# A change to a kernel

A Trainium2 kernel in Tile. Each change is traced through the code before it is run; then its result is given, and at the end why.

## The inputs

From the reference program:

~~~python
kernel_name = 'mk_flamingo_gated_d1_seqx_r8_0289f3'
~~~

The reference program's inputs, by name, type and shape:

~~~text
x: float32 [32, 64, 512]
ctx_4096: float32 [32, 64, 512]
fside_Bx32xSxS2_0: float32 [32, 32, 64, 64]
mask_BxSxS2_bk0: bool [32, 64, 64]
g_xattn: float32 [1]
g_ffn: float32 [1]
L0_xattn_Wq: float32 [512, 4096]
L0_xattn_Wk: float32 [512, 4096]
L0_xattn_Wv: float32 [512, 4096]
L0_xattn_Wo: float32 [4096, 512]
L0_ffn_weight: float32 [512, 512]
L0_ffn_bias: float32 [512]
L0_ffn_lora_A: float32 [3, 16, 512]
L0_ffn_lora_B: float32 [3, 512, 16]
L0_ffn_lora_start_indices: int32 [4]
~~~

## The kernel

This version passes the check below. Parts that the changes do not touch are left out, as marked.

~~~python
import math
from contextlib import ExitStack
import concourse.bass as bass
import concourse.tile as tile
from concourse import mybir
from concourse.masks import make_identity
from concourse._compat import with_exitstack
F32 = mybir.dt.float32
F32R = mybir.dt.float32r
I32 = mybir.dt.int32
U8 = mybir.dt.uint8
AF = mybir.ActivationFunctionType
ALU = mybir.AluOpType
AX = mybir.AxisListType
P = 128
D = 512
KT = D // P
H = 32
S = 64
NB = 32
NPH = 2
TP = NB * S // NPH
NCH = TP // 512
NT = TP // P
NPR = H // 2
# ... lines 26 to 28 left out
BROW = 63
EPS = 1e-5
BIG = 1e30
SCALE = 1.0 / math.sqrt(128.0)
X_TAGS = [f"x{i}" for i in range(7)]
# ... lines 34 to 40 stand in the diff
    const = ctx.enter_context(tc.tile_pool(name="const", bufs=1))
    slot = ctx.enter_context(tc.tile_pool(name="slot", bufs=1))
    wbp = ctx.enter_context(tc.tile_pool(name="wb", bufs=9))
    rwp = ctx.enter_context(tc.tile_pool(name="rw", bufs=1))
    wsp = ctx.enter_context(tc.tile_pool(name="ws", bufs=1))
    kqp = ctx.enter_context(tc.tile_pool(name="kq", bufs=2))
    rows = ctx.enter_context(tc.tile_pool(name="rows", bufs=2))
    st = ctx.enter_context(tc.tile_pool(name="st", bufs=2))
    dram = ctx.enter_context(tc.tile_pool(name="dram", bufs=1, space=bass.MemoryType.DRAM))
    psp = ctx.enter_context(tc.tile_pool(name="ps", bufs=8, space=PS))
    ctx.enter_context(tc.manual_schedule())
    streams = []
    def beat():
        for g in list(streams):
            if next(g, True):
                streams.remove(g)
    def drain(g):
        if g is not None and g in streams:
            streams.remove(g)
            for _ in g:
                pass
    ident = const.tile([P, P], F32, name="ident")
# ... lines 63 to 68 stand in the diff
    def psum(name, shape=(P, 512)):
        return psp.tile(list(shape), F32, tag="ps", name=name)
    def split(raw, hi, lo, eng):
        nc.scalar.copy(hi, raw)
        eng.tensor_tensor(lo, raw, hi.bitcast(F32), ALU.subtract)
    def mm3(ps, terms, start=True, stop=True):
        n = len(terms)
        i = 0
        for (ah, al), (bh, bl) in terms:
            for a, b in ((ah, bh), (ah, bl), (al, bh)):
                nc.tensor.matmul(ps, a, b, start=start and i == 0, stop=stop and i == 3 * n - 1,
                                 skip_group_check=True)
                i += 1
    def ln_moments(xt, mv, nm):
        stats = st.tile([P, 6], F32, tag="stats", name=f"stats{nm}")
        nc.vector.bn_stats(stats, xt)
        nc.vector.bn_aggr(mv, stats)
    def ln_rstd(mv, nm, out, key, bufs=3, eng=None):
        eng = eng or nc.vector
        n = mv.shape[1]
        v = st.tile([P, n], F32, tag="v", name=f"v{nm}", bufs=3)
        y = st.tile([P, n], F32, tag="y" if bufs == 3 else "yf", name=f"y{nm}", bufs=bufs)
        a = st.tile([P, n], F32, tag="a", name=f"a{nm}", bufs=3)
        eng.tensor_scalar(v, mv[:, :, 1], EPS, None, ALU.add)
        yield
        eng.tensor_scalar(y.bitcast(I32), v.bitcast(I32), -0.5, float(0x5F3759DF), ALU.mult, ALU.add)
        yield
        eng.tensor_scalar(v, v, -0.5, None, ALU.mult)
        for it in range(3):
            yield
            eng.tensor_tensor(a, y, y, ALU.mult)
            yield
            eng.tensor_tensor(a, a, v, ALU.mult)
# ... lines 102 to 104 left out
            eng.tensor_tensor(y, y, a, ALU.mult)
        out[key] = y
    def ln_apply(xn, xt, mv, y, t):
        nc.vector.tensor_scalar(xn, xt, mv[:, t, 0:1], y[:, t:t + 1], ALU.subtract, ALU.mult)
    def transposes(xn, nm):
        ps = psum(f"tp{nm}", (P, KT, P))
        for kt in range(KT):
            nc.tensor.transpose(ps[:, kt, :], xn[:, kt * P:(kt + 1) * P], ident)
        return ps
# ... lines 114 to 116 left out
        for kt in range(2):
            split(raw[kt], hi[kt], lo[kt], eng)
        return list(zip(hi, lo))
    def act_block(q, raw, tags, nm, eng):
        t = big(tags[ORDER.index(q)], [P, 2, 2, 512], F32R, f"{nm}{q}")
        return act_split(raw, [t[:, 0, kt] for kt in range(2)], [t[:, 1, kt] for kt in range(2)], eng)
    def sum_blocks(f, tags, nm, eng, out):
        b11, b21, b12, b22 = parts(f)
        t2 = [rows.tile([P, 512], F32, tag="row", name=f"{nm}t2_{kt}") for kt in range(2)]
        def sub(o, a, b):
            for kt in range(2):
                eng.tensor_tensor(o[kt], a[kt], b[kt], ALU.subtract)
# ... lines 129 to 143 left out
    def steps(todo, eng):
        def cast(k):
            if k < len(todo) and todo[k] and todo[k][0] == "split":
                nc.scalar.copy(todo[k][2](), todo[k][1])
        cast(0)
        for k, x in enumerate(todo):
            if x and x[0] == "split":
                eng.tensor_tensor(x[3](), x[1], x[2]().bitcast(F32), ALU.subtract)
            elif x and x[0] == "do":
                x[1]()
            elif x:
# ... lines 155 to 157 left out
    def turned_sums(f, nm, eng, keep):
        b11, b21, b12, b22 = parts(f)
        t1 = [rows.tile([P, 512], F32, tag="row", name=f"{nm}t1_{kt}") for kt in range(2)]
        keep.update(t1=t1)
        return steps([(t1[kt], b12[kt], b11[kt], ALU.subtract) for kt in range(2)]
                     + [(b12[kt], b22[kt], b12[kt], ALU.subtract) for kt in range(2)], eng)
    def turned_blocks(f, tags, nm, eng, keep, t4, out, bias, clear):
        b11, b21, t3, b22 = parts(f)
        t1, t2 = keep["t1"], b11
        def piece(q, r, kt):
            def tile_of(hl):
                if q not in keep:
                    keep[q] = big(tags[ORDER.index(q)], [P, 2, 2, 512], F32R, f"{nm}{q}")
# ... lines 171 to 173 left out
        def both(q, r):
            return [piece(q, r, 0), piece(q, r, 1)]
# ... lines 176 to 180 left out
    def weight_steps(raw, sums, tile_of, nm, eng, out, order):
# ... lines 182 to 186 left out
        src = {"p1": a11, "p6": s2, "p7": s3, "p5": s1, "p2": a12, "p4": a22, "p3": s4}
        made = {"s1": (s1, a21, a22, ALU.add), "s2": (s2, a22, s3, ALU.subtract),
                "s3": (s3, a11, a21, ALU.subtract), "s4": (s4, a12, s2, ALU.subtract)}
        tiles, count = {}, {}
# ... lines 191 to 195 left out
        todo = []
# ... lines 197 to 208 left out
    def fetch(kind, n, tag, pieces=1):
        raw = rwp.tile([P, 1024], F32, tag=tag, name=f"raw{kind}{n}")
        w = 1024 // pieces
        for i in range(pieces):
            sl = slice(i * w, (i + 1) * w)
            nc.sync.dma_start(out=raw[:, sl], in_={"k": wk, "q": wq, "o": wo}[kind][n % NPR][:, sl])
        raw_of[kind, n] = raw
    def pair_blocks(kind, n, eng):
# ... lines 217 to 219 left out
        tiles, ws = {}, []
        def sums():
            if not ws:
                ws.append(wsp.tile([P, 1024], F32, tag="ws", name=f"ws{kind}{n}"))
            return [ws[0][:, i * 256:(i + 1) * 256] for i in range(4)]
        def src(q):
# ... lines 226 to 228 left out
        def do(*ops):
            for q in ops:
                if q[0] == "s":
                    s1, s2, s3, s4 = sums()
                    eng.tensor_tensor(*{"s1": (s1, a21, a22, ALU.add), "s2": (s2, a22, s3, ALU.subtract),
                                        "s3": (s3, a11, a21, ALU.subtract),
                                        "s4": (s4, a12, s2, ALU.subtract)}[q])
                elif q[0] == "h":
# ... lines 237 to 239 left out
                    nc.scalar.copy(t[:, 0], src(q))
                else:
                    q = q[1:]
                    t = tiles[q]
                    eng.tensor_tensor(t[:, 1], src(q), t[:, 0].bitcast(F32), ALU.subtract)
# ... lines 245 to 247 left out
    def prep(kind, n, eng, wait=0, at=0):
        for _ in range(wait if at == 0 else 0):
            yield
        do = pair_blocks(kind, n, eng)
        for k, ops in enumerate(PREP):
# ... lines 253 to 257 left out
    def prep_plain(n, eng, only=None):
        raw = raw_of[("k", n)]
        out = wt.setdefault(("k", n), {})
        for i, a in enumerate(("a11", "a12", "a21", "a22")):
# ... lines 262 to 271 left out
    def blocks_v(p, g, rot, sums, eng, order):
        raw = [pieces(r) for r in raw_of.pop(("v", p, g))]
# ... lines 274 to 279 left out
        return weight_steps(raw, sums, lambda q, nm: big(rot[(7 * g + ORDER.index(q)) % 9], [P, 2, 1024], F32R, nm),
                             f"wv{p}_{g}", eng, out, order)
    def product(ps, q, w, a, sl, first):
# ... lines 283 to 286 left out
        mm3(ps, terms, start=first)
    def unit(w, a, sl, dst, nm, carry=()):
        def add(o, i, ps):
            nc.vector.tensor_tensor(o, ps, i, ALU.add)
        px = psum(f"px{nm}")
        product(px, "p1", w, a, sl, True)
        u = dst[0, 1]
        nc.scalar.copy(u, px)
# ... lines 295 to 297 left out
        py = psum(f"py{nm}")
# ... lines 299 to 301 left out
        pv = psum(f"pv{nm}")
        product(pv, "p7", w, a, sl, True)
        add(dst[1, 1], u, pv)
        beat()
        pz = psum(f"pz{nm}")
        product(pz, "p5", w, a, sl, True)
        add(dst[1, 1], dst[1, 1], pz)
        beat()
        product(px, "p2", w, a, sl, False)
        nc.scalar.copy(dst[0, 0], px)
        beat()
        def end():
            product(pv, "p4", w, a, sl, False)
            add(dst[1, 0], u, pv)
            beat()
            product(pz, "p3", w, a, sl, False)
            add(u, u, pz)
            beat()
        return end
    def plain_half(w, b, dst, nm, j):
        ps = [psum(f"pp{nm}_{j}_{i}") for i in range(2)]
        for d in range(2):
            for i in range(2):
                mm3(ps[i], list(zip(w[f"a{i + 1}{d + 1}"], b[d + 1, j + 1])), start=d == 0)
                if d:
                    nc.scalar.copy(dst[i, j], ps[i])
                beat()
    def k_tile(g):
        return kqp.tile([P, 2, TP], F32, tag="kq", name=f"kT{g}")
    def k_dst(kt):
        return {(i, j): kt[:, i, j * 512:(j + 1) * 512] for i in range(2) for j in range(2)}
    mv2 = const.tile([P, NPH * NT, 2], F32, name="mv2")
    tg = {}
    def load_ctx(p, f, second=0):
        for j in range(NCH):
# ... lines 337 to 342 stand in the diff
        def block(q, raw, eng=nc.vector):
            t = big(tags[ORDER.index(q)], [P, 2, 2, 512], F32R, f"{nm}{q}")
            out[q] = []
            for kt in range(2):
                split(raw[kt], t[:, 0, kt], t[:, 1, kt], eng)
                out[q].append((t[:, 0, kt], t[:, 1, kt]))
                yield
        prep_plain(g, weng, ("a11",))
        yield from block("p1", b11, weng)
        prep_plain(g, weng, ("a21",))
        yield from block("p2", b21, weng)
# ... lines 354 to 356 left out
        while not gate:
            yield
        raw_of.pop(("k", g))
        fetch("k", g + 2, "r0")
        yield
        b12t = [rwp.tile([P, 2, 512], F32R, tag=f"r{2 + i}", name=f"{nm}b12{i}") for i in range(2)]
        plain[1, 2] = []
        for kt in range(2):
            split(b12[kt], b12t[0][:, kt], b12t[1][:, kt], nc.vector)
            plain[1, 2].append((b12t[0][:, kt], b12t[1][:, kt]))
            yield
        yield from block("p3", b22)
        plain[2, 2] = out["p3"]
        for a in ("a11", "a21", "a12", "a22"):
            prep_plain(g + 1, weng, (a,))
            yield
        raw_of.pop(("k", g + 1))
# ... lines 374 to 380 stand in the diff
    fetch("k", 1, "r1")
    first = {}, {}
    for _ in first_blocks(0, f, X_TAGS, "c0", nc.vector, *first):
        pass
    for nm, src in (("x", gx), ("f", gf)):
        raw = const.tile([P, 1], F32, name=f"g{nm}r")
        nc.sync.dma_start(out=raw, in_=src.partition_broadcast(P))
# ... lines 388 to 390 left out
    def adapters():
        for nm, raw in list(tg.items()):
# ... lines 393 to 411 left out
        nc.sync.dma_start(out=sti, in_=starts.partition_broadcast(P))
# ... lines 413 to 427 left out
        nc.vector.tensor_scalar(amask, cnt, target, lastrow, ALU.is_equal, ALU.add)
        yield
    adapt = adapters()
    carry = []
    def x_load(p, t, nm):
# ... lines 433 to 441 stand in the diff
        for _ in g:
            yield
            for _ in range(k - 1):
                yield
    def key_blocks(p):
        def none(*ops):
            pass
        prev, nxt = none, pair_blocks("k", p * NPR + 2, nc.gpsimd)
        nxt("hp1")
        for n in range(2, NPR + 1):
# ... lines 452 to 458 left out
            if 2 < n and n + 1 < NPR:
                fetch("k", p * NPR + n + 1, f"r{(n + 1) % 2}")
            cur("s3", "hp7")
            yield
            for ops in (("s2", "lp7", "hp6"), ("s1", "lp6", "hp5"), ("s4", "lp5", "hp2"), ("lp2",)):
                cur(*ops)
                if ops[0] == "lp2" and n + 1 < NPR:
                    nxt = pair_blocks("k", p * NPR + n + 1, nc.gpsimd)
# ... lines 467 to 470 left out
    def x_stats(p):
        mv = st.tile([P, NT, 2], F32, tag="mv", name=f"mv{p}", bufs=1)
        xt = x_load(p, 0, "xs")
        for t in range(NT):
            nx = x_load(p, t + 1, "xs") if t + 1 < NT else None
            for _ in range(3):
                yield
            ln_moments(xt, mv[:, t, :], f"x{p}_{t}")
            xt = nx
# ... lines 480 to 498 stand in the diff
        nc.sync.dma_start(out=m8, in_=mask[p])
        for _ in range(4):
            yield
        mf = rows.tile([P, NT, S], F32, tag="row", name=f"mf{p}")
        nc.vector.tensor_copy(mf.rearrange("p a b -> p (a b)"), m8)
        yield
        rv = const.tile([P, NT], F32, tag=f"rv{p}", name=f"rv{p}")
        nc.vector.tensor_reduce(rv, mf, AX.X, ALU.max)
        nc.vector.tensor_scalar(rv, rv, tg["x"], None, ALU.mult)
        yield
        madd = const.tile([P, NT, S], F32, tag="madd", name=f"madd{p}")
        nc.vector.tensor_scalar(madd, mf, -1.0, BIG, ALU.add, ALU.mult)
        masks[p] = madd, rv
    def acc_stats(p, acc):
        for t in range(NT):
            ln_moments(acc[t], mv2[:, p * NT + t, :], f"r{p}_{t}")
            yield
    def acc_rstd(p):
        for c in range(p * NCH, (p + 1) * NCH):
            yield from ln_rstd(mv2[:, c * 4:(c + 1) * 4, :], f"f{c}", rstd, c, 5)
            yield
    def stage_a(p, first, fc, res, rot, more, enter, kt0):
        xc, plain = first
        f = None
        for n in range(NPR):
            g = p * NPR + n
            if n == 0:
                sums = sum_blocks(fc, res, f"c{p}", nc.vector, xc)
                streams.append(sums)
            if n == 1:
                keys = key_blocks(p)
                streams.append(keys)
            if n == 3:
                f = [big(f"f{j}", [P, KT, 512], F32, f"xf{p}_{j}") for j in range(2)]
                t7 = big(rot[7], [P, 2, 1024], F32, f"wvr{p}_0a")
                t8 = big(rot[8], [P, 2, 1024], F32, f"wvr{p}_0b")
                fetch_v(p, 0, [t7[:, 0], t7[:, 1], t8[:, 0], t8[:, 1]])
                if more:
                    streams.append(paced(more, 2))
                xstat = x_stats(p)
                streams.append(xstat)
            if n == 5:
# ... lines 541 to 550 stand in the diff
                for i in range(2):
                    nc.sync.dma_start(out=kd[p][n][:, i, :], in_=kt[:, i, :])
            if n < 2:
                for j in range(1 if kt is kt0 else 0, 2):
                    plain_half(w, plain, k_dst(kt), f"k{g}", j)
                store()
            else:
# ... lines 558 to 571 stand in the diff
                t4 = pieces(rwp.tile([P, 1024], F32, tag="r1", name=f"x{p}t4"))
                fetch("q", p * NPR, "r0")
                bias = enter()
                streams.append(turned_blocks(f, [rot[(7 * NG + i) % 9] for i in range(7)], f"x{p}", nc.gpsimd, keep,
                                             t4, xq, bias, enter))
            for t in range(4):
                if t == 1:
                    if g + 1 < NG:
                        raw = [rwp.tile([P, 1024], F32, tag=f"r{i}", name=f"wvr{p}_{g + 1}_{i}") for i in range(4)]
                        fetch_v(p, g + 1, raw)
                        streams.append(blocks_v(p, g + 1, rot, None, nc.gpsimd, V_ORDER))
                    if g == NG - 2:
                        keep = {}
                        streams.append(turned_sums(f, f"x{p}", nc.gpsimd, keep))
                if t == 2 and g == NG - 1:
                    streams.append(prep("q", p * NPR, nc.gpsimd))
                vt = kqp.tile([P, 4, 512], F32, tag="kq", name=f"vt{p}_{g}_{t}")
                dst = {(i, j): vt[:, i * 2 + j, :] for i in range(2) for j in range(2)}
                after = unit(wt["v", p, g], xc, slice(t * P, (t + 1) * P), dst, f"v{p}_{g}_{t}", tuple(carry))
# ... lines 591 to 596 left out
        return xq
    def attention(p, res, rest):
        b = {}
        def load_k(n):
            b["k", n] = big(res[1 + n % 2], [P, 2, TP], F32, f"kB{p}_{n}")
            nc.sync.dma_start(out=b["k", n], in_=kd[p][n])
        def load_v(n):
            b["v", n] = big(res[3], [P, NT, 256], F32, f"v{p}_{n}")
            nc.sync.dma_start(out=b["v", n], in_=vd[p][n // 2][:, :, n % 2 * 256:(n % 2 + 1) * 256])
        def load_bias(n):
            for i in range(2):
                nc.sync.dma_start(out=sm[n % 2][:, i].rearrange("p a b -> p (a b)"), in_=bias[p, 2 * n + i])
        def bias_mask(n):
            for _ in range(4):
                yield
            for i in range(2):
                t = sm[n % 2][:, i]
                nc.gpsimd.tensor_tensor(t, t, masks[p][0], ALU.add)
                yield
        def bias_add(i):
# ... lines 617 to 636 stand in the diff
            cl = big(rest[1], [P, 2, TP], F32R, f"cl{p}")
            acc_t = [big(res[5 + i], [P, 4, 512], F32, f"acc{p}_{i}") for i in range(2)]
            acc.extend(acc_t[t // 4][:, t % 4, :] for t in range(NT))
# ... lines 640 to 647 stand in the diff
                for h in range(2):
                    tok = slice(t * P + h * S, t * P + (h + 1) * S)
                    nc.tensor.matmul(ps[h * S:(h + 1) * S, t, :], qT[:, i, tok], kT[:, i, tok], start=True, stop=True)
            s = sm[n % 2][:, i]
            nc.vector.scalar_tensor_tensor(s, ps, SCALE, s, ALU.mult, ALU.add)
            mx = st.tile([P, NT], F32, tag="mx", name=f"mx{p}_{n}_{i}")
# ... lines 654 to 660 stand in the diff
        def normed(n, wait):
            for _ in range(wait):
                yield
            for i in range(2):
                t = sm[n % 2][:, i]
                r = st.tile([P, NT], F32, tag="r", name=f"r{p}_{n}_{i}")
                nc.vector.tensor_reduce(r, t, AX.X, ALU.add)
                nc.vector.reciprocal(r, r)
# ... lines 669 to 692 stand in the diff
        def pv(n, cs=(0, 1)):
            drain(b["s", n])
            for c in cs:
                for i in range(2):
# ... lines 697 to 703 stand in the diff
                    beat()
            if cs[-1] == 1 and n + 1 < NPR:
                load_v(n + 1)
                if ("n", n + 1) in b:
                    drain(b["n", n + 1])
                    b["s", n + 1] = turned(n + 1)
                    next(b["s", n + 1])
                    next(b["s", n + 1])
# ... lines 712 to 718 stand in the diff
                split(raw[:, sl], t[:, 0, sl], t[:, 1, sl], nc.gpsimd)
                yield
            if n + 1 < NPR:
                fetch("o", p * NPR + n + 1, "r1")
        def oproj(n, ts=range(NT), beside=None):
            drain(ob.get(n))
            w = b["o", n]
            for t in ts:
                ps = psum(f"pa{p}_{n}_{t}")
                sl = slice(t * P, (t + 1) * P)
                mm3(ps, [((ch[:, i, sl], cl[:, i, sl]),
                          (w[:, 0, i * 512:(i + 1) * 512], w[:, 1, i * 512:(i + 1) * 512])) for i in range(2)])
                nc.vector.tensor_tensor(acc[t], ps, acc[t], ALU.add)
                if n == NPR - 1 and p < NPH - 1:
                    nc.sync.dma_start(out=x1d[t * P:(t + 1) * P, :], in_=acc[t])
                beat()
                if beside:
                    beside(t)
        ob, qT = {}, {}
# ... lines 738 to 744 stand in the diff
                streams.append(qb[n])
            def q_unit(n):
                g = p * NPR + n
# ... lines 748 to 770 stand in the diff
                for n in ns:
                    for i in range(2):
                        scores(n, i, qT[n], b["k", n])
# ... lines 774 to 797 stand in the diff
                q_unit(a)
                start_o(a - 2)
                pv(a - 2)
                q_unit(a + 1)
                oproj(a - 2)
# ... lines 803 to 823 stand in the diff
            last(lambda t: oproj(n, range(t, t + 1)), acc)
        return enter, run
    act, low, ffn_w, acc1, x1t = {}, {}, {}, [], {}
# ... lines 827 to 833 stand in the diff
        x1t[c] = big(f"f{c}", [P, 4, D], F32, f"x1t{c}")
# ... lines 835 to 845 stand in the diff
        br = raw[:, 0:512]
        nc.gpsimd.memset(br, 0.0)
        nc.sync.dma_start(out=ar, in_=la.rearrange("k p r -> p k r"))
        nc.sync.dma_start(out=br[0:NL * R, :], in_=lb)
        nc.sync.dma_start(out=br[64:64 + NL * R, :], in_=lb)
        nc.sync.dma_start(out=br[BROW:BROW + 1, :], in_=bffn.unsqueeze(0))
        a2 = wbp.tile([P, KT, P], F32R, tag="wb", name="a2")
        nc.gpsimd.memset(a2.bitcast(F32), 0.0)
        ffn_w.update(ar=ar, br=br, a2=a2)
    def ffn_weights(tags):
        wf = [big(tags[i], [P, KT, 512], F32R, f"wf{i}") for i in range(2)]
        ffn_w.update(wf=wf, tags=tags)
# ... lines 858 to 864 stand in the diff
        nc.scalar.copy(b2[1][64:P, :], br[64:P, :])
        nc.gpsimd.tensor_tensor(b2[1][0:64, :], br[0:64, :], b2[0][0:64, :].bitcast(F32), ALU.subtract)
        nc.scalar.copy(a2[:, :, 0:NL * R], ar)
        nc.gpsimd.tensor_tensor(a2[:, :, 64:64 + NL * R], ar, a2[:, :, 0:NL * R].bitcast(F32), ALU.subtract)
        ffn_w["xn"] = big(tags[6], [P, 4, D], F32, "xn")
# ... lines 870 to 872 left out
    def ffn_norm(c, t):
        mv = mv2[:, c * 4:(c + 1) * 4, :]
        if t == 0:
            act[c] = [big(ffn_w["tags"][2 + 2 * (c % 2) + i], [P, KT, 512], F32R, f"fa{c}_{i}") for i in range(2)]
        ln_apply(ffn_w["xn"][:, t, :], x1_row(c, t), mv, rstd[c], t)
    def ffn_tile(c, t):
        hi, lo = act[c]
        ps = transposes(ffn_w["xn"][:, t, :], f"f{c}_{t}")
        h = hi[:, :, t * P:(t + 1) * P]
        nc.scalar.copy(h, ps)
        nc.vector.tensor_tensor(lo[:, :, t * P:(t + 1) * P], ps, h.bitcast(F32), ALU.subtract)
    def ffn_lora(c):
        hi, lo = act[c]
        a2 = ffn_w["a2"]
        ps = psum(f"pt{c}")
        for kt in range(KT):
            nc.tensor.matmul(ps, a2[:, kt, :], hi[:, kt, :], start=kt == 0, stop=False)
            nc.tensor.matmul(ps, a2[:, kt, :], lo[:, kt, :], start=False, stop=kt == KT - 1)
        tm = frow(f"tm{c}").rearrange("p (a b) -> p a b", b=S)
        nc.vector.scalar_tensor_tensor(
            tm, ps.rearrange("p (a b) -> p a b", b=S), lastrow,
            amask[:, c * 8:(c + 1) * 8].unsqueeze(2).to_broadcast([P, 8, S]), ALU.add, ALU.mult)
        tt = kqp.tile([P, 2, 512], F32R, tag="kq", name=f"thl{c}")
        tm = tm.rearrange("p a b -> p (a b)")
        nc.scalar.copy(tt[:, 0], tm)
        nc.vector.tensor_tensor(tt[64:P, 1], tm[0:64], tt[0:64, 0].bitcast(F32), ALU.subtract)
        nc.scalar.copy(tt[0:64, 1], tm[0:64])
        low[c] = tt[:, 0], tt[:, 1]
    def ffn_out(c, t):
        hi, lo = act[c]
        wf = ffn_w["wf"]
        sl = slice(t * P, (t + 1) * P)
        ps = psum(f"pf{c}_{t}")
        mm3(ps, [((hi[:, kt, sl], lo[:, kt, sl]), (wf[0][:, kt, :], wf[1][:, kt, :])) for kt in range(KT)], stop=False)
        for i in range(2):
            nc.tensor.matmul(ps, low[c][i][:, sl], ffn_w["b2"][i], start=False, stop=i == 1, skip_group_check=True)
        xt = x1_row(c, t)
        ot = frow(f"ot{c}_{t}")
        w = D // 2 if c * 4 + t == NPH * NT - 1 else D
        for d in range(0, D, w):
            nc.vector.scalar_tensor_tensor(ot[:, d:d + w], ps[:, d:d + w], tg["f"], xt[:, d:d + w], ALU.mult, ALU.add)
            nc.sync.dma_start(out=out[c * 4 + t][:, d:d + w], in_=ot[:, d:d + w])
        beat()
    def ffn_chunk(c, beside=lambda t: None, first=True):
        more = c + 1 < NPH * NCH
# ... lines 918 to 920 left out
        for t in range(4):
            if more:
                ffn_tile(c + 1, t)
# ... lines 924 to 926 left out
            beside(t)
    rot, res = Y_TAGS, X_TAGS
    more = kt0 = None
    for p in range(NPH):
        qt = [rot[(7 * NG + i) % 9] for i in range(7)]
        rest = [t for t in rot if t not in qt]
        enter, run = attention(p, res, rest)
        xq = stage_a(p, first, f, res, rot, more, enter, kt0)
        if p < NPH - 1:
            f, gate = [], []
            first = {}, {}
# ... lines 938 to 944 stand in the diff
                streams.append(fb)
            def fill():
                nonlocal kt0
                g = (p + 1) * NPR
                kt0 = k_tile(g)
# ... lines 950 to 971 stand in the diff
                drain(weights)
                ffn_chunk(0, first=False)
            def last(o, acc):
                acc1.extend(acc)
                def moments(t):
                    ln_moments(acc[t], mv2[:, p * NT + t, :], f"r{p}_{t}")
                def rstd_of(c):
                    for _ in ln_rstd(mv2[:, c * 4:(c + 1) * 4, :], f"f{c}", rstd, c, 5, nc.gpsimd):
                        pass
                def rest_of(t):
# ... lines 982 to 984 left out
                    if t == 1:
                        rstd_of(NPH * NCH - 1)
                    if t == 3:
                        ffn_norm(3, 0)
                for t in range(NT):
                    o(t)
                    if t < 4:
                        moments(t)
                    if t == 3:
                        rstd_of(NPH * NCH - 2)
# ... lines 995 to 1001 stand in the diff
           L0_ffn_lora_start_indices):
    import numpy as np
    import concourse.bacc as bacc
    from concourse.bass_utils import run_bass_kernel_spmd
    A = np.asarray
    C = np.ascontiguousarray
    ntok = NB * S
    def pairs(w):
# ... lines 1010 to 1015 stand in the diff
        "mask": C(A(mask_BxSxS2_bk0).reshape(NPH, NT, 2, S, S).transpose(0, 2, 3, 1, 4).reshape(NPH, P, NT * S)),
        "gx": A(g_xattn),
        "gf": A(g_ffn),
        "wq": pairs(L0_xattn_Wq),
        "wk": pairs(L0_xattn_Wk),
        "wv": C(A(L0_xattn_Wv).reshape(2, 2, P, NG, 2, 512).transpose(3, 4, 0, 2, 1, 5).reshape(NG, 4, P, 1024)),
        "wo": C(A(L0_xattn_Wo).reshape(NPR, 2, P, D).transpose(0, 2, 1, 3).reshape(NPR, P, 1024)),
        "wffn": C(A(L0_ffn_weight).T.reshape(KT, P, D)),
        "bffn": A(L0_ffn_bias),
        "la": C(A(L0_ffn_lora_A).reshape(NL * R, D).T.reshape(KT, P, NL * R)),
        "lb": C(A(L0_ffn_lora_B).transpose(0, 2, 1).reshape(NL * R, D)),
        "starts": A(L0_ffn_lora_start_indices),
    }
    nc = bacc.Bacc("TRN2", target_bir_lowering=False, num_devices=1)
    args = [nc.dram_tensor(n, a.shape, mybir.dt.from_np(a.dtype), kind="ExternalInput").ap()
            for n, a in arrays.items()]
    args.append(nc.dram_tensor("out", (ntok // P, P, D), F32, kind="ExternalOutput").ap())
    with tile.TileContext(nc) as tc:
        flamingo_block(tc, *args)
    r = run_bass_kernel_spmd(nc, [arrays], core_ids=[0])
    return r.results[0]["out"].reshape(NB, S, D)
~~~

## The check

Each version is built for the chip and then run in the instruction-level simulator with its race detector on. The run must end, and the outputs must be finite and agree with the reference within bounds. A version can fail by a data race, a semaphore race, a deadlock, NaN or inf, wrong values, a read of memory that it has not written, or a refusal by the build. The simulator fills memory that was never written with NaN and refuses most reads of bytes that still belong to an earlier tile. Tile gives a tile its slot at its first write; tiles of one tag take their slots in the order in which the code first writes them, while other ready work may be reordered; a deadlock over slots is found when the kernel is built.

## Change 1, to the kernel above

~~~diff
--- before.py
+++ after.py
@@ -34,7 +34,7 @@
 Y_TAGS = [f"y{i}" for i in range(7)] + ["z0", "z1"]
 ORDER = ("p1", "p6", "p7", "p5", "p2", "p4", "p3")
 @with_exitstack
-def flamingo_block(ctx: ExitStack, tc: tile.TileContext, x, ctxT, bias, mask, gx, gf,
+def flamingo_block(ctx: ExitStack, tc: tile.TileContext, x, xT, ctxT, bias, mask, gx, gf,
                    wq, wk, wv, wo, wffn, bffn, la, lb, starts, out):
     nc = tc.nc
     PS = bass.MemoryType.PSUM
@@ -63,6 +63,7 @@
     make_identity(nc, ident)
     x1d = dram.tile([NT * P, D], F32, name="x1d")
     kd = [[dram.tile([P, 2, TP], F32, name=f"kd{p}_{n}") for n in range(NPR)] for p in range(NPH)]
+    lnd = [dram.tile([2, NT, P], F32, name=f"lnd{p}") for p in range(NPH)]
     vd = [[dram.tile([P, NT, 512], F32, name=f"vd{p}_{g}") for g in range(2 * NG)] for p in range(NPH)]
     def big(tag, shape, dt, name):
         return slot.tile(shape, dt, tag=tag, name=name)
@@ -337,6 +338,7 @@
             for kt in range(KT):
                 eng = nc.scalar if j == 0 and kt < second else nc.sync
                 eng.dma_start(out=f[j][:, kt, :], in_=ctxT[p * NCH + j, kt])
+                yield
     def first_blocks(p, f, tags, nm, weng, out, plain, gate=(True,)):
         g = p * NPR
         b11, b21, b12, b22 = parts(f)
@@ -374,7 +376,8 @@
         fetch("k", g + 3, "r1")
     f = [big(f"f{j}", [P, KT, 512], F32, f"c0_{j}") for j in range(2)]
     fetch("k", 0, "r0", 4)
-    load_ctx(0, f, 2)
+    for _ in load_ctx(0, f, 2):
+        pass
     warm = psum("warm")
     for i in range(8):
         nc.tensor.matmul(warm[:, :P], ident, ident, start=True, stop=True)
@@ -433,9 +436,6 @@
         xt = rows.tile([P, D], F32, tag="row", name=f"{nm}{p}_{t}")
         nc.sync.dma_start(out=xt, in_=x[p * NT + t])
         return xt
-    def x_turn(xt, f, p, t):
-        ps = transposes(xt, f"x{p}_{t}")
-        nc.scalar.copy(f[t // 4][:, :, (t % 4) * P:(t % 4 + 1) * P], ps)
     V_ORDER = [None] * 5 + ("s3 s3 p1 p1 s2 s2 s1 p6 p6 s1 p7 p7 s4 p5 p5 p2 p2 s4 p4 p4 p3 p3").split()
     K_ORDER = "s3 s3 p1 p1 s2 s2 s1 s1 p6 p6 p5 p5 p7 p7 p2 p2 s4 s4 p4 p4 p3 p3".split()
     def paced(g, k):
@@ -480,19 +480,26 @@
         yield
         mvx[p] = mv
         yield from ln_rstd(mv, f"x{p}", rx, p)
-    def x_turns(p, f):
+    def x_spread(p):
         mv, y = mvx[p], rx[p]
-        xt = x_load(p, 0, "xt")
-        for t in range(NT):
-            nx = x_load(p, t + 1, "xt") if t + 1 < NT else None
-            for _ in range(2):
-                yield
-            ln_apply(xt, xt, mv, y, t)
+        m, mt = [st.tile([P, 4, NT], F32, tag=f"m{i}", name=f"m{i}{p}", bufs=1) for i in range(2)]
+        for i in range(4):
+            nc.vector.tensor_copy(m[:, i], y if i % 2 else mv[:, :, 0])
+        nc.vector.transpose(mt.rearrange("p a b -> p (a b)"), m.rearrange("p a b -> p (a b)"))
+        for i in range(4):
+            nc.sync.dma_start(out=lnd[p].rearrange("s t (b q) -> b (s t) q", b=4)[i],
+                              in_=mt[i * 32:i * 32 + 2 * NT].rearrange("p a b -> p (a b)"))
+    def x_norm(p, f):
+        for j in range(NCH):
+            row = [rows.tile([P, 512], F32, tag="row", name=f"ln{p}_{j}_{i}") for i in range(2)]
+            for i in range(2):
+                nc.sync.dma_start(out=row[i], in_=lnd[p][i].rearrange("t q -> (t q)")[j * 512:(j + 1) * 512].partition_broadcast(P))
             for _ in range(3):
                 yield
-            x_turn(xt, f, p, t)
-            xt = nx
-            yield
+            for op, r in ((ALU.subtract, row[0]), (ALU.mult, row[1])):
+                for kt in range(KT):
+                    nc.vector.tensor_tensor(f[j][:, kt, :], f[j][:, kt, :], r, op)
+                    yield
     masks = {}
     def mask_stream(p):
         m8 = st.tile([P, 512], U8, tag="m8", name=f"m8{p}", bufs=1)
@@ -541,10 +548,12 @@
                 vsum = [None] + [rwp.tile([P, 1024], F32, tag=f"r{2 + i}", name=f"vs{p}_0_{i}") for i in range(2)] + [None]
                 v0 = paced(blocks_v(p, 0, rot, vsum, nc.vector, K_ORDER), 3)
                 streams.append(v0)
-            if n == 9:
+            if 6 <= n < 6 + KT:
+                for j in range(NCH):
+                    nc.sync.dma_start(out=f[j][:, n - 6, :], in_=xT[p * NCH + j, n - 6])
+            if n == 10:
                 drain(xstat)
-                xturn = x_turns(p, f)
-                streams.append(xturn)
+                x_spread(p)
             kt = kt0 if n == 0 and kt0 else k_tile(g)
             w = wt[("k", g)]
             def store(kt=kt, n=n):
@@ -558,14 +567,16 @@
                 if n == 2:
                     drain(sums)
                 carry[:] = [unit(w, xc, None, k_dst(kt), f"k{g}", tuple(carry)), store]
-        drain(xturn)
         drain(v0)
+        xnorm = paced(x_norm(p, f), 2)
+        streams.append(xnorm)
         xq = {}
         for g in range(NG):
-            if g == 1:
+            if g == 1 and p:
+                streams.append(acc_rstd(p - 1))
+            if g == 2:
+                drain(xnorm)
                 streams.append(mask_stream(p))
-                if p:
-                    streams.append(acc_rstd(p - 1))
                 if p == 0:
                     streams.append(adapt)
             if g == NG - 1:
@@ -617,20 +628,20 @@
             t = sm[0][:, i]
             nc.gpsimd.tensor_tensor(t, t, masks[p][0], ALU.add)
         def enter():
-            nonlocal pt, sm
+            nonlocal sm
             if not sm:
                 sm = [rwp.tile([P, 2, NT, S], F32, tag=f"r{2 + i}", name=f"sm{p}_{i}") for i in range(2)]
                 load_bias(0)
                 return bias_add
-            if not pt:
-                pt = big(res[0], [P, 2, NT, P], F32, f"pt{p}")
-                nc.vector.memset(pt, 0.0)
+            if not pts:
+                pts.append(big(res[0], [P, 2, NT, P], F32, f"pt{p}"))
+                nc.vector.memset(pts[0], 0.0)
                 return
             fetch("q", p * NPR + 1, "r0")
             load_k(0)
+            load_v(0)
             load_bias(1)
             load_k(1)
-            load_v(0)
         def enter_late():
             nonlocal acc_t, ch, cl
             ch = big(rest[0], [P, 2, TP], F32R, f"ch{p}")
@@ -640,8 +651,8 @@
             fetch("o", p * NPR, "r1")
             for t in range(NT):
                 nc.sync.dma_start(out=acc[t], in_=x[p * NT + t])
-        pt = acc_t = sm = ch = cl = None
-        acc = []
+        acc_t = sm = ch = cl = None
+        acc, pts = [], []
         def scores(n, i, qT, kT):
             ps = psum(f"ps{p}_{n}_{i}", (P, NT, S))
             for t in range(NT):
@@ -654,7 +665,10 @@
             nc.vector.tensor_reduce(mx, s, AX.X, ALU.max)
             nc.gpsimd.tensor_tensor(s, s, mx.unsqueeze(2).to_broadcast([P, NT, S]), ALU.subtract)
             beat()
-            streams.append(exped(s))
+            if n:
+                streams.append(exped(s))
+            else:
+                nc.scalar.activation(s, s, AF.Exp)
         def exped(s):
             nc.scalar.activation(s, s, AF.Exp)
             yield
@@ -669,24 +683,72 @@
                 nc.vector.tensor_tensor(r, r, masks[p][1], ALU.mult)
                 nc.gpsimd.tensor_tensor(t, t, r.unsqueeze(2).to_broadcast([P, NT, S]), ALU.mult)
                 yield
+        quads = [(h, qi, ki) for h in range(2) for qi in range(2) for ki in range(2)]
+        def copy(f, n, i, of, h, qi, ki):
+            src = slice(h * 64 + qi * 32, h * 64 + qi * 32 + 32)
+            dst = slice(h * 64 + ki * 32, h * 64 + ki * 32 + 32)
+            f(pts[n > NPR - 2][dst, i, :, src], of[src, :, ki * 32:(ki + 1) * 32])
+        def turn(tp, n, i):
+            nc.vector.transpose(tp.rearrange("p a b -> p (a b)"), sm[n % 2][:, i].rearrange("p a b -> p (a b)"))
         def turned(n, pace=(1, 2, 2, 3, 2, 2, 2, 2)):
             tp = []
             for i in range(2):
                 tp.append(rows.tile([P, NT, S], F32, tag="row", name=f"tp{p}_{n}_{i}"))
-                nc.vector.transpose(tp[i].rearrange("p a b -> p (a b)"), sm[n % 2][:, i].rearrange("p a b -> p (a b)"))
+                turn(tp[i], n, i)
                 yield
             if n + 2 < NPR:
                 load_bias(n + 2)
                 b["m", n + 2] = bias_mask(n + 2)
                 streams.append(b["m", n + 2])
-            todo = [(i, h, qi, ki) for i in range(2) for h in range(2) for qi in range(2) for ki in range(2)]
+            todo = [(i, q) for i in range(2) for q in quads]
             for k in pace:
-                for i, h, qi, ki in todo[:k]:
-                    src = slice(h * 64 + qi * 32, h * 64 + qi * 32 + 32)
-                    dst = slice(h * 64 + ki * 32, h * 64 + ki * 32 + 32)
-                    nc.scalar.copy(pt[dst, i, :, src], tp[i][src, :, ki * 32:(ki + 1) * 32])
+                for i, q in todo[:k]:
+                    copy(nc.scalar.copy, n, i, tp[i], *q)
                 del todo[:k]
                 yield
+        def first_turned():
+            n = 0
+            tp = rows.tile([P, NT, S], F32, tag="row", name=f"tp{p}_{n}")
+            turn(tp, n, 0)
+            yield
+            for k, q in enumerate(quads):
+                copy(nc.scalar.copy, n, 0, tp, *q)
+                copy(nc.vector.transpose, n, 1, sm[0][:, 1], *q)
+                if k % 3 == 2:
+                    yield
+            load_bias(2)
+            b["m", 2] = bias_mask(2)
+            streams.append(b["m", 2])
+        def last_turned():
+            n = NPR - 2
+            z = kqp.tile([P, 2, NT, S], F32, tag="kq", name=f"tz{p}")
+            tp = [rows.tile([P, NT, S], F32, tag="row", name=f"tp{p}_{n}_{i}") for i in range(2)]
+            pts.append(big(res[1], [P, 2, NT, P], F32, f"pz{p}"))
+            yield from normed(n, 0)
+            for i, _ in enumerate(normed(n + 1, 0)):
+                turn(tp[i], n, i)
+                yield
+            todo = [(n, i, q) for i in range(2) for q in quads]
+            def copies(k):
+                for m, i, q in todo[:k]:
+                    copy(nc.scalar.copy, m, i, tp[i] if m == n else z[:, i], *q)
+                del todo[:k]
+            for i in range(2):
+                turn(z[:, i], n + 1, i)
+                copies(3)
+                yield
+            for h in range(2):
+                nc.vector.memset(pts[1][h * S:(h + 1) * S, :, :, (1 - h) * S:(2 - h) * S], 0.0)
+                copies(3)
+                yield
+            copies(4)
+            def rest():
+                todo.extend((n + 1, i, q) for i in range(2) for q in quads)
+                while todo:
+                    copies(4)
+                    yield
+            b["s", n + 1] = rest()
+            streams.append(b["s", n + 1])
         def both(*gs):
             for g in gs:
                 yield from g
@@ -697,7 +759,7 @@
                     ps = psum(f"po{p}_{n}_{i}_{c}")
                     for t in range(4):
                         nc.tensor.matmul(ps[:, t * P:(t + 1) * P], b["v", n][:, c * 4 + t, i * P:(i + 1) * P],
-                                         pt[:, i, c * 4 + t, :], start=True, stop=True)
+                                         pts[n > NPR - 2][:, i, c * 4 + t, :], start=True, stop=True)
                     sl = slice(c * 512, (c + 1) * 512)
                     nc.scalar.copy(ch[:, i, sl], ps)
                     nc.vector.tensor_tensor(cl[:, i, sl], ps, ch[:, i, sl].bitcast(F32), ALU.subtract)
@@ -712,7 +774,7 @@
                     streams.append(b["s", n + 1])
         def prep_o(n):
             raw = raw_of.pop(("o", p * NPR + n))
-            t = big(res[4] if n < NPR - 1 else res[1], [P, 2, 1024], F32R, f"wo{p}_{n}")
+            t = big(res[2 if n == NPR - 2 else 4], [P, 2, 1024], F32R, f"wo{p}_{n}")
             b["o", n] = t
             for i in range(2):
                 sl = slice(i * 512, (i + 1) * 512)
@@ -738,7 +800,7 @@
         def start_o(n):
             ob[n] = prep_o(n)
             streams.append(ob[n])
-        def run(xq, prefetch, before_last, last_unit, fill, last, between=None):
+        def run(xq, prefetch, before_last, last_unit, fill, freed, last, between=None):
             qb = {}
             def start_q(n, *a):
                 qb[n] = prep("q", p * NPR + n, *a)
@@ -748,23 +810,20 @@
                 drain(qb.get(n))
                 if n == 0:
                     start_q(1, nc.vector, 2)
-                elif n == 1:
-                    fetch("q", g + 1, "r0")
-                    start_q(2, nc.gpsimd, 3)
                 elif n == NPR - 1:
                     before_last()
                 elif n % 2:
+                    fetch("q", g + 1, "r0")
+                else:
                     start_q(n + 1, nc.gpsimd)
-                else:
-                    fetch("q", g + 1, "r0")
                 qT[n] = kqp.tile([P, 2, TP], F32, tag="kq", name=f"qT{g}")
                 end = unit(wt[("q", g)], xq, None, k_dst(qT[n]), f"q{g}", tuple(carry))
                 carry.clear()
                 end()
-                if 1 < n < NPR - 1 and n % 2 == 0:
-                    start_q(n + 1, nc.gpsimd)
                 if n == NPR - 1:
                     last_unit()
+                elif n % 2 and n > 1:
+                    start_q(n + 1, nc.gpsimd)
             def score(*ns):
                 for n in ns:
                     drain(b.get(("m", n)))
@@ -774,24 +833,36 @@
                 for n in ns:
                     if n + 2 < NPR:
                         load_k(n + 2)
-                for k, n in enumerate(ns):
-                    b["n", n] = normed(n, 1 + 4 * k)
-                    if k or n == NPR - 1:
-                        streams.append(b["n", n])
-                    else:
-                        b["s", n] = both(b.pop(("n", n)), turned(n))
-                        streams.append(b["s", n])
+                n = ns[0]
+                if n == 0:
+                    b["s", n] = both(normed(n, 0), first_turned())
+                elif n == NPR - 2:
+                    b["s", n] = last_turned()
+                else:
+                    b["s", n] = both(normed(n, 1), turned(n))
+                streams.append(b["s", n])
+                if 1 < n < NPR - 2:
+                    b["n", n + 1] = normed(n + 1, 5)
+                    streams.append(b["n", n + 1])
             q_unit(0)
             enter_late()
-            start_o(0)
             b["m", 1] = bias_mask(1)
             score(0)
             streams.append(b["m", 1])
+            start_o(0)
             q_unit(1)
+            pv(0)
+            start_q(2, nc.gpsimd)
+            score(1)
+            oproj(0)
+            drain(qb[2])
+            fetch("q", p * NPR + 3, "r0")
             q_unit(2)
-            pv(0)
-            score(1, 2)
-            for a in range(3, NPR - 1, 2):
+            start_o(1)
+            pv(1)
+            q_unit(3)
+            score(2, 3)
+            for a in range(4, NPR, 2):
                 drain(qb[a])
                 fetch("q", p * NPR + a + 1, "r0")
                 oproj(a - 3)
@@ -803,21 +874,20 @@
                 start_o(a - 1)
                 pv(a - 1)
                 score(a, a + 1)
-                if a == NPR - 5:
-                    prefetch()
+                if a == NPR - 8:
+                    streams.append(paced(prefetch(), 4))
             n = NPR - 1
-            oproj(n - 3)
-            q_unit(n)
-            start_o(n - 2)
-            pv(n - 2)
-            score(n)
-            oproj(n - 2, beside=between)
+            oproj(n - 2, range(4), between)
+            fill()
+            oproj(n - 2, range(4, 6))
             start_o(n - 1)
-            pv(n - 1)
-            fill()
-            drain(ob[n - 1])
+            pv(n - 1, (0,))
+            oproj(n - 2, range(6, NT))
+            pv(n - 1, (1,))
             start_o(n)
             oproj(n - 1, range(4))
+            drain(ob[n])
+            freed()
             pv(n, (0,))
             oproj(n - 1, range(4, NT))
             pv(n, (1,))
@@ -827,7 +897,7 @@
     rk = [0]
     def frow(nm):
         rk[0] += 1
-        return rwp.tile([P, 512], F32, tag=("r0", "r2", "r3")[rk[0] % 3], name=nm)
+        return rwp.tile([P, 512], F32, tag=("r2", "r0", "r3" if rk[0] > 5 else "r2")[rk[0] % 3], name=nm)
     def x1_row(c, t):
         return acc1[(c % NCH) * 4 + t] if c // NCH == NPH - 1 else x1t[c][:, t, :]
     def x1_load(c):
@@ -835,11 +905,13 @@
         for t in range(4):
             r = c * 4 + t
             nc.sync.dma_start(out=x1t[c][:, t, :], in_=x1d[r * P:(r + 1) * P, :])
+            yield
     def ffn_fetch():
         ffn_w["raw"] = big("f1", [P, KT, 512], F32, "wfr")
         for kt in range(KT):
             nc.sync.dma_start(out=ffn_w["raw"][:, kt, :], in_=wffn[kt])
-        x1_load(0)
+            yield
+        yield from x1_load(0)
     def ffn_rows():
         raw = rwp.tile([P, 1024], F32, tag="r0", name="abr")
         ar = raw[:, 512:512 + KT * NL * R].rearrange("p (k r) -> p k r", k=KT)
@@ -858,7 +930,7 @@
         for kt in range(KT):
             split(ffn_w["raw"][:, kt, :], wf[0][:, kt, :], wf[1][:, kt, :], nc.gpsimd)
             yield
-        x1_load(1)
+        streams.append(paced(x1_load(1), 2))
         ar, br, a2 = ffn_w["ar"], ffn_w["br"], ffn_w["a2"]
         b2 = ffn_w["b2"] = [wbp.tile([P, 512], F32R, tag="wb", name=f"b2{i}") for i in range(2)]
         nc.scalar.copy(b2[0], br)
@@ -938,7 +1010,7 @@
             fb = first_blocks(p + 1, f, qt, f"c{p + 1}", nc.gpsimd, *first, gate)
             def prefetch():
                 f.extend([big(f"f{j}", [P, KT, 512], F32, f"c{p + 1}_{j}") for j in range(2)])
-                load_ctx(p + 1, f)
+                yield from load_ctx(p + 1, f)
             def before_last():
                 fetch("k", (p + 1) * NPR, "r0")
             def last_unit():
@@ -950,22 +1022,22 @@
                 while (2, 1) not in first[1]:
                     next(fb)
                 plain_half(wt["k", g], first[1], k_dst(kt0), f"k{g}", 0)
+            def freed():
+                fetch("k", (p + 1) * NPR + 1, "r1")
+                gate.append(True)
             def last(o, acc):
                 nonlocal more
-                fetch("k", (p + 1) * NPR + 1, "r1")
-                gate.append(True)
                 for t in range(NT):
                     o(t)
                 drain(fb)
                 more = acc_stats(p, acc)
-            run(xq, prefetch, before_last, last_unit, fill, last)
+            run(xq, prefetch, before_last, last_unit, fill, freed, last)
         else:
             weights = ffn_weights(qt)
             def last_unit():
                 streams.append(weights)
             def between(t):
-                if 1 <= t < 5:
-                    ffn_tile(0, t - 1)
+                ffn_tile(0, t)
                 if t == 2:
                     ffn_norm(1, 0)
             def fill():
@@ -995,7 +1067,7 @@
                 ffn_chunk(1, rest_of)
                 ffn_chunk(2, first=False)
                 ffn_chunk(3)
-            run(xq, ffn_fetch, ffn_rows, last_unit, fill, last, between)
+            run(xq, ffn_fetch, ffn_rows, last_unit, fill, lambda: None, last, between)
         res, rot = qt, res + rest
 def kernel(x, ctx_4096, fside_Bx32xSxS2_0, mask_BxSxS2_bk0, g_xattn, g_ffn, L0_xattn_Wq, L0_xattn_Wk,
            L0_xattn_Wv, L0_xattn_Wo, L0_ffn_weight, L0_ffn_bias, L0_ffn_lora_A, L0_ffn_lora_B,
@@ -1010,6 +1082,7 @@
         return C(A(w).reshape(2, 2, P, NPR, 2, P).transpose(3, 2, 4, 0, 1, 5).reshape(NPR, P, 1024))
     arrays = {
         "x": C(A(x).reshape(ntok // P, P, D)),
+        "xT": C(A(x).reshape(NPH * NCH, 512, KT, P).transpose(0, 2, 3, 1)),
         "ctxT": C(A(ctx_4096).reshape(NPH * NCH, 512, KT, P).transpose(0, 2, 3, 1)),
         "bias": C(A(fside_Bx32xSxS2_0).reshape(NPH, NT, 2, H, S, S).transpose(0, 3, 2, 4, 1, 5)
                   .reshape(NPH, H, P, NT * S)),
~~~

### Trace

1. Hunks in order.
 - Signature and `arrays`: new `xT`.
 - `lnd`: DRAM `[2,8,128]` per phase.
 - `load_ctx` becomes a generator; the first call is exhausted by a `for`.
 - `x_turn`/`x_turns` (PE transposes, tag `ps`, tag `row`) go; `x_spread` (st tags `m0`,`m1`) and `x_norm` (2 `row` tiles) come.
 - `stage_a`: `xT` DMA into `f` at n=6..9, `x_spread` at n=10, `xnorm` over g=0,1, mask and adapt at g=2.
 - `enter`: `pt` becomes list `pts`; `load_v(0)` moves up.
 - `scores`: exp directly for n=0.
 - `first_turned`, `last_turned`: tags `row`, `kq`, `res[1]`.
 - `pv` reads `pts[n > NPR - 2]`; `prep_o` uses `res[2]` for n=14, else `res[4]`.
 - `run`: new order of units, `freed` added.
 - `frow` tags, `x1_load`, `ffn_fetch` as generators, `between`.

2. Sizes. TP=1024, NT=8, KT=4, NPR=16, NCH=2. `NG` is left out, but `vd[p][n // 2]` for n<16 against `range(2 * NG)` gives 4.

3. `x_spread`. Is the layout right? `m` is `[128,4,8]`: columns 0-7 mean, 8-15 rstd, then repeated, all 32 written. The 32x32 block transpose gives `mt[32b+c, q] = m[32b+q, c]`. The DMA takes rows 32i..32i+15, where c=8s+t, into `"s t (b q) -> b (s t) q"`[i], shape [16,32]. Strides s=1024, t=128 merge. Token t*128+32b+q gets its own value. `drain(xstat)` precedes it, so `mvx[p]` and `rx[p]` exist.

4. `x_norm`. `xT` is (4, KT, 128, 512): features on partitions, tokens on the free axis, exactly what the transposed `f` held. `row[0]` is the mean of tokens j*512.. and `row[1]` the rstd; subtract then multiply equals `ln_apply`. All four kt slices come at n=6,7,8,9, for both j, before `xnorm` is created. The tags f0/f1 held the context; its last reader `sums` is drained at n=2. Closed by `drain(sums)`.

5. Do `row` tiles (bufs=2) lock up? `xs` loads end at `drain(xstat)`. The j=1 rows wait only on j=0 vector operations already issued. At g=2 `drain(xnorm)` comes before `mask_stream` is appended and before `turned_sums` at t==1. `mask_stream` writes `mf` at its fifth beat; the t=0 unit and its carry give about seven, with `mf` last read on the seventh. `t1` then gets slots whose readers are already issued. Whether `adapters` takes `row` tiles is in left-out lines; no verdict from it.

6. `masks[p]` is read by `bias_add`, handed over at g==3; the mask ends within g=2. `tg["x"]` keeps its relative order, since both streams move together.

7. `enter`: first call makes `sm`, second `pts[0]` with a full memset, third the loads. `if not pts` tests an empty list, then one of length 1. Moving `load_v(0)` (`res[3]`) before `load_k(1)` (`res[2]`) changes only order on one queue.

8. q preparation by hand. `q_unit(0)` starts q1; `q_unit(1)` fetches q2; `start_q(2)` follows `pv(0)`; drain, fetch q3; `q_unit(2)` starts q3; `q_unit(3)` fetches q4 and afterwards starts q4. Loop a=4: drain q4, fetch q5, `q_unit(4)` starts q5, `q_unit(5)` fetches and starts q6. At a=14: fetch q15, `q_unit(14)` starts q15, and `q_unit(15)` runs `before_last` and `last_unit`. Every `raw_of` entry is present before its pop.

9. Scores and turns. `score(0)` streams `both(normed(0, 0), first_turned())`; its exponentials were issued in `scores`. `pv(0)` drains it, so `b["m", 2]` exists before `score(2, 3)`. `score(1)` sets `b["s", 1]`; `("n", 1)` is absent, so the end of `pv(0)` does nothing extra. `score(2, 3)` sets `("n", 3)`, used by the end of `pv(2)`. k loads go to `res[1]`/`res[2]` after the scores that read them.

10. `first_turned`: does the direct transpose match? `sm[src, t, ki*32+k]` by 32x32 blocks goes to `pts[0][dst+k, 1, t, src+q]`, the same destination as transpose plus copy. Each run is 32 elements, so blocks stay whole with [32, 8, 32] patterns. One SBUF input, so the different-quadrant hang case for two SBUF inputs (the Trainium skill, VectorE page) does not arise. Other transposes here are flattened to two dims; these are three-dimensional, and the Trainium skill does not say that this is refused. `load_bias(2)` comes after the last read of `sm[0]`.

11. `last_turned` (n=14). 16 copies: 3+3+3+3+4 = 16, so `todo` is empty before `rest` extends it with n=15. n=14 goes to `pts[0]`, n=15 to `pts[1]`. `pts[1]` off-diagonal halves: memset of partitions h*64.. by columns (1-h)*64..; the eight quads fill the diagonal. Every byte that `pv(15)` reads is written. `res[1]` held k14, whose scores are issued. `drain(b["s", 15])` closes the copies.

12. `kq` (2 slots): qT14 and qT15 are dead after `score(14, 15)`. `z` and then `kt0` (phase 0) or `thl0` (phase 1) take them: two live tiles, two slots. The next request comes after `pv(15)` drained `rest`, if `thl1` belongs to chunk 1 as one `tm` and four `ot` per chunk suggest.

13. `sm` tags r2/r3 against `frow`. rk=1..5 give r0, r2, r2, r0, r2; r3 appears only from rk=8. Does r2 hang in `fill`? Four beats of `oproj(n - 2, range(4), between)` precede. Beats 1-2 run `normed(14)`; beats 3-4 run `normed(15)` with `turn(tp[0])` and `turn(tp[1])`. After four, every read of `sm[0]` is issued. `exped` streams stand earlier in the list, so exp comes first. r3 waits on beats 5-6, which chunk 0 provides.

14. Phase 0: `freed` refills r1 and opens the gate for r2/r3. It stands after `drain(ob[n])` with n=15 (r1 consumed) and after `pv(14)` drained the last `sm[1]` read.

15. `prep_o`: wo14 in `res[2]` (k15 is dead). wo15 in `res[4]` after `oproj(13)` ended at range(6, NT). `prep_o(14)` must fetch o15 before `prep_o(15)` pops: six beats lie between, three are needed.

16. Generators. `prefetch` paced by 4 from a=8 has 8 steps, 32 beats; several loop rounds remain. `x1_load(1)` starts at about the fifth beat after `last_unit`; `ffn_norm(1, 0)` comes after 8+4+4+3 beats, so `x1t[1]` row 0 is loaded. `ffn_tile(0, 0)` has about 17 beats of `weights` before it, more than formerly; the tail of `ffn_weights` is left out.

17. Weighing. No fault is found. The riskiest new access is the three-dimensional `nc.vector.transpose` into `pts[0]`, closed by the 32-element runs and the full memset of `pts[0]`. Next is `frow` on r2 inside `fill`, closed by the exact four beats. Residual risk is in `adapters` and the builder's view of the 3-D transpose. The forecast is a pass.

Verdict before the run: it passes the check (chance of passing: 77 in 100).

### Result

The version passed the check. It also gave the right result on a Trainium2 chip.

## Why change 1 passed

A near version deadlocked:

~~~text
DeadlockException: Deadlock detected!
Tile ot0_0_13944 (needed by I-13945, InstTensorScalarPtr from kernel.py::986) is waiting for a slot of tag 'r2' of pool 'rw' (bufs=1); all of that tag's slots are held by sm1_0_9577.
If the tiles on a line above must be live at the same time, raise bufs= for their tag or give some of them another tag.
  line 1107, in kernel: with tile.TileContext(nc) as tc:
~~~

From that version to this one:

~~~diff
--- before.py
+++ after.py
@@ -725,5 +725,4 @@
             tp = [rows.tile([P, NT, S], F32, tag="row", name=f"tp{p}_{n}_{i}") for i in range(2)]
             pts.append(big(res[1], [P, 2, NT, P], F32, f"pz{p}"))
-            yield
             yield from normed(n, 0)
             for i, _ in enumerate(normed(n + 1, 0)):
~~~

The tight place is tag `r2` in phase 1. `sm1_0` holds its only slot. `frow` gives `tm0` (rk=1) `r0` and `ot0_0` (rk=2) `r2`. `fill()` runs `ffn_chunk(0, first=False)` after `oproj(n - 2, range(4), between)`, which makes exactly four beats.

`score(14, 15)` has streamed `last_turned()`. Beats 1 and 2 run `normed(n, 0)`. Beats 3 and 4 run `turn(tp[i], n, i)` inside the enumeration of `normed(n + 1, 0)`. `turn` reads `sm[n % 2]`, which is `sm[0]` for n=14. The fourth beat therefore issues the last read of `sm1_0`, just before `ot0_0` is written.

The near version has one extra `yield` before `yield from normed(n, 0)`. Four beats then reach only `turn(tp[0], ...)`. The turn of `tp[1]` would come in beat 5, and `ffn_out` calls `beat()` only after writing `ot`. Under `tc.manual_schedule()` the write of `ot0_0` stands ahead of the read that would free its slot. The message names this pair: `ot0_0_13944` waits for `r2`, held by `sm1_0_9577`.

The rule comes from the code and the message: under `tc.manual_schedule()` and with `bufs=1`, the holder's last access must be issued before the next tile's first write if both are on the same engine.

The trace in hindsight. The forecast was right. Step 13 decided it: its four-beat count is exactly the margin that the near version loses, though step 17 ranked it second.

Step 12 is false in phase 1: "`z` and then `kt0` (phase 0) or `thl0` (phase 1)". `z` is first written in beat 5. `ffn_out(0, 0)` needs `low[0]`, and the near version's deadlock shows no beat before `ot0_0`, so `thl0` is written before `z`. Two tiles in two slots still fit.

The run settles the three-dimensional transpose left open in step 10, in the simulator and on the chip, and the `adapters` doubt of step 5. Steps 5, 12 and 16 rested partly on left-out lines.

To carry over. When a manually ordered kernel hands a one-slot tag from a tile read in a generator to a tile written by straight code, count the generator's steps to its last read against the beats issued before that write; one extra `yield` can deadlock it.
